# A change to a kernel

A Trainium2 kernel in raw Bass. Each change is traced through the code before it is run; then its result is given, and at the end why.

## The kernel

This version passes the check below. Parts that the changes do not touch are left out, as marked.

~~~python
from contextlib import ExitStack
import numpy as np
import concourse.bass as bass
from concourse import mybir
F32 = mybir.dt.float32
F32R = mybir.dt.float32r
BF16 = mybir.dt.bfloat16
U32 = mybir.dt.uint32
ALU = mybir.AluOpType
ACT = mybir.ActivationFunctionType
AX_X = mybir.AxisListType.X
P = 128
EPS = 1e-5
SENTINEL = -1.0e30
TAKEN = -3.0e30
EMPTIED = 8
class Queue:
    def __init__(self, engine):
        self.e, self.met = engine, {}
    def wait_ge(self, sem, value):
        if value > self.met.get(sem.name, 0):
            self.met[sem.name] = value
            self.e.wait_ge(sem, value)
class Steps:
    def __init__(self, sem):
        self.sem, self.n = sem, 0
    def up(self):
        self.n += 1
        return self.sem, 1
SUBS = 40
PLACES = {
# ... lines 32 to 35 left out
    "load_v": 109.8, "v_copy": 115, "c_done": 136.57, "ln1D": 136.7, "ln2D": 140.72, "d_turn": 142.5,
    "d_logits": 143.42, "d_top": 150.95, "d_pos": 156.45, "d_gate": 149.31, "d_up": 149.37, "d_down": 163.62,
}
MIX = ((51.52, 53.45, 53.91, 55.4, 56.05, 59.41, 60.15, 61.03, 61.08, 62.26, 63.45, 63.96),
       (73.98, 74.22, 77.05, 78.78, 79.1, 82.83, 83.06, 83.85, 86.15, 86.86, 88.53, 88.81))
HALF = {"A": (-0.5, 9.5), "C": (99.5, 109.5)}
HALF_PLACES = {
    "spread": {("A", 0): (1.59,), ("A", 1): (-2.87,),
        ("C", 0): (-1.7,), ("C", 1): (-1.08,)},
    "s1": {("A", 0): (1.69, 6.24, 8.42, 9.66), ("A", 1): (0.96, 3.42, 5.76, 7.15),
        ("C", 0): (2.56, 3.79, 4.09, 7.1), ("C", 1): (-0.38, 1.88, 5.7, 7.89)},
    "max_rows": {("A", 0): (11.65,), ("A", 1): (13.66,),
        ("C", 0): (9.14,), ("C", 1): (12.76,)},
    "s2": {("A", 0): (15.26, 18.69, 22.33, 23.76), ("A", 1): (14.1, 16.98, 19.59, 21.65),
        ("C", 0): (12.8, 16.47, 18.57, 20.85), ("C", 1): (16.36, 18.67, 20.41, 21.08)},
    "av": {("A", 0): (23.05, 28.47), ("A", 1): (21.92, 22.05),
        ("C", 0): (21.76, 22.06), ("C", 1): (20.41, 21.45)},
    "out_turn": {("A", 0): (34.65,), ("A", 1): (27.65,),
        ("C", 0): (27.38,), ("C", 1): (24.75,)},
}
W_MIX = tuple(10 * s + 1 + 2 * k for s in range(4) for k in range(3))
def pieces(NB, L, NE):
    halves = sorted((SUBS * b + HALF[kind][h], kind, b, h) for kind in "AC" for b in range(NB) for h in range(2))
    number = {u[1:]: i for i, u in enumerate(halves)}
    J = {}
    for _, kind, b, h in halves:
        J.setdefault((kind, b), len(J))
    placed = [(p, ("w_mix", i)) for i, p in enumerate(W_MIX)]
    for b in range(NB):
        for what, p in PLACES.items():
            piece = (what[:3], what[3], b) if what[:2] == "ln" else (what, b)
            placed.append((SUBS * b + p, piece))
        placed += [(SUBS * b + p, ("mix", b, n, e)) for n in range(2) for e, p in enumerate(MIX[n])]
        for kind in "AC":
            for h in range(2):
                job = (kind, b, J[kind, b], h, number[kind, b, h])
                for what, table in HALF_PLACES.items():
                    at = table[kind, h]
                    for i, p in enumerate(at):
                        placed.append((SUBS * b + HALF[kind][h] + p, (what, *job, i) if len(at) > 1 else (what, *job)))
    placed.sort(key=lambda v: v[0])
    yield from (piece for _, piece in placed)
    for e in range(NE + 2):
        if e < NE:
            yield ("e_turn", e)
        if 0 <= e - 1 < NE:
            yield ("e_gate", e - 1)
        if e >= 2:
            yield ("e_down", e - 2)
def build(nc, x_in, ctx_in, ctxT_in, wqT_in, wkvT_in, woT_in, qk_cols_in, bv_cols_in, bo_in, pw_in, uT_in,
          w1T_in, w2T_in, b2_in, rT_in, wg_in, wu_in, wd_in, wsgu_in, wsd_in, out_pad):
    NB, S, D = x_in.shape
    T = NB * S
    TILES = S // P
    DT = D // P
    H, HD = 16, D // 16
    PAIRS = H // 2
    HP = PAIRS // 2
    ROWS = P // 2
    L = w1T_in.shape[1]
    KR = 3
    NE = rT_in.shape[2]
    CAP = 128
    FH = wg_in.shape[2]
    FC = FH // 2
    ROW = D + NE + 1
    SLOTS = NE * CAP
    NXB = 5
    NU = 4
    K1, K2 = 3 * HD, 3 * HD + 2
    HB, HQ = 32, 4
    TERMS = ((0, 0), (1, 0), (0, 1))
    order = list(pieces(NB, L, NE))
    slots_dram = nc.dram_tensor("expert_slots", (SLOTS, ROW), F32, kind="Internal").ap()
    ctx = ExitStack()
    with ctx:
        def sb(name, shape, dt=F32):
            return ctx.enter_context(nc.sbuf_tensor(name, list(shape), dt))
        def ps(name):
            return ctx.enter_context(nc.psum_tensor(name, [P, 512], F32))
        def sem(name):
            return ctx.enter_context(nc.semaphore(name))
        def sems(name, n):
            return [sem(f"{name}{i}") for i in range(n)]
        identr = sb("identr", (P, P), F32R)
        ident = identr[:, :].bitcast(F32)
        before = sb("before", (P, P), BF16)
# ... lines 123 to 127 left out
        bv_cols = sb("bv_cols", (P, DT, 2))
        token_no = sb("token_no", (P, 1))
        expert_end = sb("expert_end", (P, NE))
        wq = [sb(f"wq_{p}", (P, DT, D), F32R) for p in "hl"]
# ... lines 132 to 146 left out
        X = [x_mem[:, i] for i in range(NXB)]
# ... lines 148 to 155 left out
        q_st = [sb(f"qst{i}", (P, HP, S), F32R) for i in range(3)]
        k_st = [sb(f"kst{i}", (P, HP, S), F32R) for i in range(3)]
        v_x = [sb(f"vx{i}", (P, TILES, H, HD + 1)) for i in range(2)]
        exps = sb("exps", (P, NU, 2, TILES, S))
        exps_flat = exps[:, :, :, :, :].rearrange("p i k t s -> p (i k t s)")
        b_raw = exps_flat[0:2, 0:D]
        out_sb = sb("out_sb", (P, 2, S))
        nm = [sb(f"nm{i}", (P, TILES, H // 2)) for i in range(2)]
        nmp = [sb(f"nmp{i}", (P, TILES, 2, 2, HP), F32R) for i in range(2)]
        mT_mem = sb("mT", (2 * 4 * HP + 16, S), F32R)
        mT = [mT_mem[32 * i:32 * i + 4 * HP] for i in range(2)]
        rsum = sb("rsum", (P, TILES, H // 2))
        stats = {k: sb(f"stats{k}", (P, 2, 6)) for k in "ARCD"}
        mv = {k: sb(f"mv{k}", (P, TILES, 2)) for k in "ARCD"}
        veps = {k: sb(f"veps{k}", (P, TILES)) for k in "ARCD"}
        rstd = {k: sb(f"rstd{k}", (P, TILES)) for k in "ARCD"}
        ctx_o = sb("ctx_o", (P, TILES, D))
        zb = sb("zb", (P, TILES, 3, L + 5))
        zr = sb("zr", (P, TILES, 3, L + 5))
        top = sb("top", (P, TILES, 3, 8))
        top3 = sb("top3", (P, TILES, 3, 8))
        zmask = zr[:, :, :, 0:L]
        zexp = sb("zexp", (P, TILES, 3, L))
        zsum = sb("zsum", (P, TILES, 3))
        Cw = [sb(f"C{i}", (P, TILES, 3, L)) for i in range(2)]
        row_mem = sb("row_mem", (P, TILES * ROW))
        row = row_mem[:, :].rearrange("p (t r) -> p t r", t=TILES)
        router_mem = sb("router_mem", (P, 2, DT, S))
        xdT = router_mem[:, 0]
        lmax = sb("lmax", (P, TILES))
        prob = sb("prob", (P, TILES, NE))
        psum_ = sb("psum_", (P, TILES))
        ptop = sb("ptop", (P, TILES, 8))
        prep = sb("prep", (P, TILES, NE))
        pmask = sb("pmask", (P, TILES, NE))
        pmask_bf = sb("pmask_bf", (P, TILES, NE), BF16)
        tsum = sb("tsum", (P, TILES))
        seen_cnt = [sb(f"seen_cnt{i}", (P, NE)) for i in range(2)]
        pos = prob
        sval = prep
        stop8 = sb("stop8", (P, TILES, 8))
        sidx = [sb(f"sidx{i}", (P, TILES, 8), U32) for i in range(2)]
        sT_a = router_mem[0:FC, 1]
        stage = [x_mem[:, NXB - 2:NXB, :, :].rearrange("p i t d -> p (i t d)"),
                 router_mem[:, :, :, :].rearrange("p a b s -> p (a b s)")]
        empty_rows = row[:, 0, :]
        NW, NX, NY = 3, 4, 3
        WGU = 2 * DT * FH
        ewgu = [exps_flat[:, i * WGU:(i + 1) * WGU].rearrange("p (u a f) -> p u a f", u=2, a=DT) for i in range(NW)]
        down_mem = [exps_flat[0:FC, NW * WGU + i * 2 * D:NW * WGU + (i + 1) * 2 * D].rearrange("p (a d) -> p a d", a=2)
                    for i in range(NW)]
        erow = [t[:, :, :].rearrange("p n s -> p (n s)")[:, i * ROW:(i + 1) * ROW].bitcast(F32)
                for t in q_st[0:2] for i in range(2)]
        eid = [sidx[0][:, 0, i:i + 1] for i in range(NX)]
        exT = [t[:, i, :].rearrange("p (a t) -> p a t", a=DT) for t in xhat for i in range(2)]
        ehid = [sT_a[:, :, i * P:(i + 1) * P] for i in range(2)]
        ey = [X[i][:, 0, :] for i in range(NY)]
        misc = ps("misc")
        mixp = [ps(f"mixp{i}") for i in range(2)]
        first, second = (ctx.enter_context(nc.psum_tensor(n, [P, 2, 512], F32)) for n in ("first", "second"))
        bank1, bank2 = ([mem[:, k, :] for k in range(2)] for mem in (first, second))
        attn_out = ps("attn_out")
        q_dram = nc.dram_tensor("q_parts", (2 * NB, 2, D, S), F32, kind="Internal").ap()
        k_dram = nc.dram_tensor("k_parts", (2, NB, 2, D, S), F32, kind="Internal").ap()
        c_w, c_init, c_add = sem("weights_in"), sem("slots_init"), sem("combine")
        c_stage = sems("stage_in", 2)
        c_x = sems("x_in", 2)
        c_ctxT, c_ctx = sem("ctxT_in"), sem("ctx_in")
        c_q, c_k, c_kc = sem("q_parts_out"), sem("k_parts_out"), sem("ctx_parts_out")
        c_spread = sems("spread_in", 3)
        c_m = sems("max_rows", 2)
        c_out = sems("out_store", 2)
        c_scat = sem("dispatch")
        c_gu, c_down = sems("gate_up_in", NW), sems("down_in", NW)
        c_er = sems("expert_rows", NX)
        p_const = sem("pool_const")
        p_c, p_v, p_xc, p_mask = (sem(f"pool_{n}") for n in ("ctx_lo", "v", "xc", "mask"))
        p_pow = {k: sem(f"pool_pow{k}") for k in "ARCD"}
        a_id, a_g, a_w, a_b = sem("act_ident"), sem("act_g"), sem("act_w"), sem("act_b")
        a_c, a_qt, a_k, a_q, a_v, a_ot, a_rt, a_ht, a_dt, a_ex = (
            sem(f"act_{n}") for n in ("ctx_hi", "qt_hi", "k_hi", "q_hi", "v", "ot_hi", "rt_hi", "ht_hi", "dt", "ex"))
        a_mT, a_e, a_out = (sem(f"act_{n}") for n in ("mT", "exp", "out"))
        a_z, a_gelu, a_c3, a_p, a_th, a_silu = (
            sem(f"act_{n}") for n in ("zexp", "gelu", "c3", "pexp", "tanh", "silu"))
        t_g, t_bo, t_kp, t_vp, t_qt, t_q, t_ot, t_o, t_rt, t_z, t_mix, t_c3, t_b2, t_ht = (
            sem(f"pe_{n}") for n in ("g", "bo", "k", "v", "qt", "q", "ot", "o", "rt", "z", "mix", "c3", "b2", "ht"))
        t_dt, t_lg, t_pos, t_gate, t_up, t_dn, t_et, t_eg, t_ed = (
            sem(f"pe_{n}") for n in ("dt", "logits", "pos", "gate", "up", "down", "e_turn", "e_gate", "e_down"))
        t_s1, t_mx, t_s2, t_av, t_out = (sem(f"pe_{n}") for n in ("s1", "mx", "s2", "av", "out"))
        v_zero, v_g, v_w, v_bo, v_b = (sem(f"dve_{n}") for n in ("zero", "g", "w", "bo", "b"))
        v_seq = sem("dve_seq")
        v_ve = {k: sem(f"dve_veps{k}") for k in "ARCD"}
        v_norm = {k: sem(f"dve_norm{k}") for k in "ARCD"}
        v_k, v_qt, v_q, v_ot, v_xo, v_rt, v_z, v_zd, v_C, v_mix, v_b2, v_ht = (
            sem(f"dve_{n}") for n in ("k", "qt", "q", "ot", "xo", "rt", "z", "zd", "C", "mix", "b2", "ht"))
        v_ld, v_mask, v_row, v_cnt, v_idx, v_h1, v_h2, v_xd, v_id, v_eh, v_ey = (
            sem(f"dve_{n}") for n in ("ldiff", "mask", "row", "cnt", "idx", "h1", "h2", "xd", "id", "eh", "ey"))
        v_max, v_nm, v_co = (sem(f"dve_{n}") for n in ("max", "nm", "co"))
        kv_srcs = [(wo, woT_in, DT * D), (wkv, wkvT_in, DT * 2 * D), (wq, wqT_in, DT * D)]
# ... lines 255 to 260 left out
        FIRST = len(kv_srcs)
        CHUNKS = len(chunks)
        HALVES = 4 * NB
        def q_parts_of(J):
            return sum(2 if kind == "A" else 1 for (kind, _), j in job_J.items() if j <= J)
        def out_rows(b):
            return out_pad[b * S:(b + 1) * S, :].rearrange("(t p) d -> p t d", p=P)
        def x_count(b):
            return 16 * (b // 2 + 1)
        def twice(v):
            return v.rearrange("(a d) -> a d", a=1).broadcast_to([2, D])
        def row_block(buf, k, r0, rows):
            return buf[ROWS * k + r0:ROWS * k + r0 + rows, :, :].bitcast(F32)
        def heads_of(src, h, k):
            return src[h * P:(h + 1) * P, :].rearrange("(n k r) s -> k r n s", k=2, r=HD)[k]
        def sync_program(sp):
            sp.e.dma_start(b_raw, twice(bo_in)).then_inc(c_w, 16)
            for dst, src in ((qk_cols[:, :, :], qk_cols_in), (bv_cols[:, :, :], bv_cols_in),
                             (b2[:, :], b2_in), (pw[:, :], pw_in), (uT[:, :], uT_in), (rT[:, :, :], rT_in),
                             (wsgu[:, :, :], wsgu_in), (wsd[:, :, :], wsd_in)):
                sp.e.dma_start(dst, src).then_inc(c_w, 16)
            def load_chunk(c):
                if c >= 2:
                    sp.wait_ge(v_w, c - 1)
                sp.e.dma_start(stage[c % 2][:, 0:chunks[c][2]], chunks[c][1]).then_inc(c_stage[c % 2], 16)
# ... lines 286 to 289 left out
            for what, *a in order:
# ... lines 291 to 298 left out
                elif what == "load_ctx":
                    b, = a
                    sp.wait_ge(p_c, b)
                    sp.wait_ge(p_v, min(NB, max(0, b - 3)))
                    sp.e.dma_start(ctxT[:, :, :], ctxT_in[b].rearrange("(a p) s -> p a s", p=P)).then_inc(c_ctxT, 16)
                elif what == "load_v":
                    b, = a
                    sp.wait_ge(p_c, min(NB, b + 4))
                    sp.wait_ge(p_v, b)
                    sp.e.dma_start(ctx_tok[:, :, :], ctx_in[b].rearrange("(t p) d -> p t d", p=P)).then_inc(c_ctx, 16)
# ... lines 309 to 321 left out
                elif what in ("store_A", "store_C"):
                    b, = a
                    J = job_J[what[-1], b]
# ... lines 325 to 359 left out
                elif what == "w_mix":
                    load_chunk(FIRST + a[0])
                    if emptied < NE:
                        sp.wait_ge(p_const, 1)
                        sp.e.dma_start(slots[:, emptied:emptied + EMPTIED, :],
                                       empty_rows.unsqueeze(1).broadcast_to([P, EMPTIED, ROW])).then_inc(c_init, 16)
                        emptied += EMPTIED
                        if emptied >= NE:
                            sp.e.dma_start(out_pad[T:T + CAP, :], empty_rows[:, 0:D]).then_inc(c_init, 16)
                elif what == "e_turn":
                    e, = a
                    if e == 0:
                        sp.wait_ge(t_av, 2 * HALVES)
                        sp.wait_ge(v_w, CHUNKS)
                        sp.wait_ge(c_scat, 256 * NB)
                        sp.wait_ge(c_out[0], 16 * (NB // 2))
                        sp.wait_ge(c_out[1], 16 * (NB // 2))
                        for n in range(NX):
                            sp.e.dma_start(erow[n], slots_dram[n * CAP:(n + 1) * CAP, :]).then_inc(c_er[n], 16)
                        for n in range(NW):
                            for u, w in enumerate((wg_in, wu_in)):
                                sp.e.dma_start(ewgu[n][:, u], w[n].rearrange("(a p) f -> p a f", p=P)).then_inc(
                                    c_gu[n], 16)
                            sp.e.dma_start(down_mem[n], wd_in[n].rearrange("(a p) d -> p a d", p=FC)).then_inc(
                                c_down[n], 16)
                elif what == "e_gate":
                    e = a[0] + NW
                    if e < NE:
                        sp.wait_ge(t_eg, e - NW + 1)
                        for u, w in enumerate((wg_in, wu_in)):
                            sp.e.dma_start(ewgu[e % NW][:, u], w[e].rearrange("(a p) f -> p a f", p=P)).then_inc(
                                c_gu[e % NW], 16)
                elif what == "e_down":
# ... lines 393 to 398 left out
                    if e < NE:
                        sp.wait_ge(v_ey, e - NX + 1)
                        sp.wait_ge(v_id, e - NX + 1)
                        sp.e.dma_start(erow[e % NX], slots_dram[e * CAP:(e + 1) * CAP, :]).then_inc(c_er[e % NX], 16)
            sp.wait_ge(c_add, 16 * NE)
            sp.wait_ge(c_init, 16 * (NE // EMPTIED + 1))
        def gpsimd_program(pool):
# ... lines 406 to 416 left out
            pool.e.memset(minus_half[:, :], -0.5).then_inc(*own.up())
            pool.e.iota(token_no[:, :], [[0, 1]], base=0, channel_multiplier=1,
                        allow_small_or_imprecise_dtypes=True).then_inc(*own.up())
            pool.e.memset(empty_rows, 0.0).then_inc(*own.up())
            pool.e.iota(expert_end[:, :], [[-CAP, NE]], base=SLOTS, channel_multiplier=0,
                        allow_small_or_imprecise_dtypes=True).then_inc(*own.up())
            pool.wait_ge(own.sem, own.n)
            pool.e.tensor_scalar(empty_rows[:, ROW - 1:ROW], token_no[:, :], float(T), None, ALU.add).then_inc(p_const, 1)
            pool.e.memset(low2[:, :], -1.0).then_inc(*own.up())
            pool.wait_ge(own.sem, own.n)
# ... lines 427 to 435 left out
            for what, *a in order:
# ... lines 437 to 443 left out
                elif what == "ln1":
                    kind, b = a
                    pool.wait_ge(v_ve[kind], b + 1)
                    pool.e.tensor_tensor(rstd[kind][:, :], veps[kind][:, :], minus_half[:, :],
                                         ALU.pow).then_inc(p_pow[kind], 1)
                elif what == "v_copy":
# ... lines 450 to 455 left out
                                       ctx_tok[:, :, :].rearrange("p t (h r) -> p t h r", h=H)).then_inc(p_v, 1)
                elif what == "c_done":
                    b, = a
                    pool.wait_ge(v_co, 2 * job_J["C", b] + 2)
                    pool.wait_ge(v_norm["C"], 2 * b + 2)
                    pool.e.tensor_tensor(X[b % NXB][:, :, :], X[b % NXB][:, :, :], ctx_o[:, :, :],
                                         ALU.add).then_inc(p_xc, 1)
                elif what == "d_top":
                    b, = a
                    pool.wait_ge(v_mask, b + 1)
                    pool.wait_ge(t_pos, b)
                    pool.e.tensor_copy(pmask_bf[:, :, :], pmask[:, :, :]).then_inc(p_mask, 1)
                elif what == "d_pos":
                    b, = a
                    pool.wait_ge(v_idx, b + 1)
                    pool.wait_ge(v_row, b + 1)
                    pool.wait_ge(v_norm["D"], 2 * b + 2)
                    pool.wait_ge(c_init, 16 * (NE // EMPTIED + 1))
                    for t in range(TILES):
                        for k in range(8):
                            pool.e.indirect_dma_start(
                                out=slots_dram, out_offset=bass.IndirectOffsetOnAxis(ap=sidx[b % 2][:, t, k:k + 1], axis=0),
                                in_=row[:, t, :], in_offset=None, bounds_check=SLOTS - 1,
                                oob_is_err=False).then_inc(c_scat, 16)
                elif what == "e_down":
                    e, = a
                    pool.wait_ge(v_ey, e + 1)
                    pool.wait_ge(v_id, e + 1)
                    pool.wait_ge(c_out[0], 16 * (NB // 2))
                    pool.wait_ge(c_out[1], 16 * (NB // 2))
                    pool.wait_ge(c_add, 16 * e)
                    pool.e.indirect_dma_start(
                        out=out_pad, out_offset=bass.IndirectOffsetOnAxis(ap=eid[e % NX], axis=0), in_=ey[e % NY],
                        in_offset=None, bounds_check=T + CAP - 1, oob_is_err=True, compute_op=ALU.add).then_inc(c_add, 16)
            pool.wait_ge(c_add, 16 * NE)
        def scalar_program(act):
# ... lines 492 to 494 left out
            def split_hi(c):
                act.wait_ge(c_stage[c % 2], 16 * (c // 2 + 1))
                act.e.copy(chunks[c][0][0], stage[c % 2][:, 0:chunks[c][2]]).then_inc(a_w, 1)
# ... lines 498 to 504 left out
            def hi(parts, sem_):
                act.e.copy(parts[0][:, :, :], misc[:, :].rearrange("p (a b) -> p a b", a=DT)).then_inc(sem_, 1)
            def hi_biased(parts, qk, sem_):
                for c in range(DT):
                    act.e.activation(parts[0][:, c, :], misc[:, c * S:(c + 1) * S], ACT.Identity,
                                     bias=qk_cols[:, qk, c:c + 1]).then_inc(sem_, 1)
            for what, *a in order:
# ... lines 512 to 537 left out
                elif what in ("q_proj", "c_turn"):
                    b, = a
                    J = job_J["A" if what == "q_proj" else "C", b]
# ... lines 541 to 547 left out
                elif what == "o_turn":
                    b, = a
                    act.wait_ge(t_ot, b + 1)
                    act.wait_ge(t_q, job_J["A", min(b + 1, NB - 1)] + 1)
                    hi(a_parts, a_ot)
                elif what == "r_turn":
# ... lines 554 to 593 left out
                elif what == "d_turn":
                    b, = a
                    act.wait_ge(t_dt, b + 1)
                    act.wait_ge(t_up, b)
                    act.wait_ge(v_w, CHUNKS)
                    act.e.copy(xdT[:, :, :], misc[:, :].rearrange("p (a b) -> p a b", a=DT)).then_inc(a_dt, 1)
                elif what == "d_logits":
                    b, = a
                    act.wait_ge(v_ld, b + 1)
                    act.e.activation(prob[:, :, :], prob[:, :, :], ACT.Exp).then_inc(a_p, 1)
                elif what == "d_gate":
                    b, = a
# ... lines 606 to 610 left out
                elif what == "e_turn":
# ... lines 612 to 615 left out
                    else:
                        act.wait_ge(t_q, HALVES // 2)
                        act.wait_ge(t_rt, NB)
                    act.e.copy(exT[e % 4], (misc, bank1[0])[e % 2][:, 0:D].rearrange("p (a t) -> p a t", a=DT)).then_inc(a_ex, 1)
                elif what == "e_gate":
                    e, = a
                    act.wait_ge(t_eg, e + 1)
                    act.wait_ge(t_ed, e - 1)
                    act.wait_ge(t_dn, NB)
                    v = mixp[e % 2][0:FC, :].rearrange("p (u f s) -> p u f s", u=2, f=2)
                    act.e.activation(ehid[e % 2], v[:, 0], ACT.Silu).then_inc(a_silu, 1)
        def vector_program(dve):
# ... lines 628 to 643 left out
            dve.e.scalar_tensor_tensor(b_rows[0:2, :], b_rows[0:2, :].bitcast(F32), low2[:, :], b_raw,
                                       ALU.mult, ALU.add).then_inc(v_b, 1)
            def split_lo(c):
                dve.wait_ge(a_w, c + 1)
                dve.e.tensor_tensor(chunks[c][0][1], stage[c % 2][:, 0:chunks[c][2]], chunks[c][0][0].bitcast(F32),
                                    ALU.subtract).then_inc(v_w, 1)
            for c in range(FIRST):
                split_lo(c)
            def lo(parts, sem_):
                dve.e.tensor_tensor(parts[1][:, :, :], misc[:, :].rearrange("p (a b) -> p a b", a=DT),
                                    parts[0][:, :, :].bitcast(F32), ALU.subtract).then_inc(sem_, 1)
            def lo_biased(parts, qk, sem_):
                for c in range(DT):
                    dve.e.scalar_tensor_tensor(parts[1][:, c, :], misc[:, c * S:(c + 1) * S], qk_cols[:, qk, c:c + 1],
                                               parts[0][:, c, :].bitcast(F32), ALU.add, ALU.subtract).then_inc(sem_, 1)
            for what, *a in order:
                if what == "w_mix":
                    split_lo(FIRST + a[0])
                elif what == "ln1":
# ... lines 663 to 670 left out
                    else:
                        dve.wait_ge(p_xc, b + 1)
                    st = stats[kind]
                    for t in range(TILES):
                        dve.e.bn_stats(st[:, t, :], src[:, t, :]).then_inc(*seq.up())
                    for t in range(TILES):
                        dve.wait_ge(v_seq, seq.n - 1)
                        dve.e.bn_aggr(mv[kind][:, t, :], st[:, t, :]).then_inc(*seq.up())
                    dve.wait_ge(v_seq, seq.n)
                    dve.e.tensor_scalar(veps[kind][:, :], mv[kind][:, :, 1], EPS, None, ALU.add).then_inc(v_ve[kind], 1)
                elif what == "ln2":
                    kind, b = a
                    src = X[b % NXB]
                    dve.wait_ge(p_pow[kind], b + 1)
                    if kind == "A":
                        dst = xhat[0]
                        dve.wait_ge(t_qt, b)
                        dve.wait_ge(t_q, job_J["C", min(b - 4, NB - 1)] + 1 if b >= 4 else 0)
                    elif kind == "R":
                        dst = xhat[1]
                        dve.wait_ge(t_rt, b)
                    elif kind == "C":
                        dst = xhat[0]
                        dve.wait_ge(t_qt, min(NB, b + 3))
                        dve.wait_ge(t_q, job_J["C", b - 1] + 1 if b else 0)
                    else:
                        dst = row
                        dve.wait_ge(c_scat, 256 * b)
                        dve.wait_ge(t_dt, b)
                        dve.wait_ge(c_init, 16 * (NE // EMPTIED + 1))
                    for t in range(TILES):
                        dve.e.tensor_scalar(dst[:, t, 0:D], src[:, t, :], mv[kind][:, t, 0:1], rstd[kind][:, t:t + 1],
                                            ALU.subtract, ALU.mult).then_inc(v_norm[kind], 1)
                elif what == "k_proj":
                    b, = a
                    dve.wait_ge(a_k, 2 * (b + 1))
                    lo_biased(k_nat, 1, v_k)
                elif what == "q_proj":
                    b, = a
                    dve.wait_ge(a_q, q_parts_of(job_J["A", b]))
# ... lines 711 to 727 left out
                elif what == "h_turn":
                    b, = a
                    dve.wait_ge(a_ht, b + 1)
                    lo(h_parts, v_ht)
                elif what == "s1":
                    kind, b, J, h, u, j = a
                    dve.wait_ge(t_s1, 4 * u + j + 1)
                    dve.e.tensor_reduce(nm[u % 2][:, :, 2 * j:2 * j + 2].rearrange("p t k -> p k t"),
                                        first[:, :, :].rearrange("p k (t s) -> p k t s", t=TILES), AX_X, ALU.max,
# ... lines 737 to 747 left out
                elif what == "out_turn":
# ... lines 749 to 756 left out
                    dve.e.tensor_tensor(
                        ctx_o[:, :, h * P:(h + 1) * P].rearrange("p t (h r) -> p t h r", r=HD), o[:, :, :, 0:HD],
                        rsum[:, :, :].unsqueeze(3).broadcast_to([P, TILES, H // 2, HD]), ALU.mult).then_inc(v_co, 1)
                elif what == "o_proj":
                    b, = a
# ... lines 762 to 770 left out
                elif what == "r_top":
# ... lines 772 to 789 left out
                    dve.wait_ge(a_z, b + 1)
                    dve.e.tensor_tensor(zexp[:, :, :, :], zexp[:, :, :, :], zmask[:, :, :, :], ALU.mult).then_inc(*seq.up())
                    dve.wait_ge(v_seq, seq.n)
                    dve.e.tensor_reduce(zsum[:, :, :], zexp[:, :, :, :], AX_X, ALU.add).then_inc(*seq.up())
# ... lines 794 to 797 left out
                    dve.e.tensor_tensor(Cw[b % 2][:, :, :, :], zexp[:, :, :, :],
                                        zsum[:, :, :].unsqueeze(3).broadcast_to([P, TILES, 3, L]),
                                        ALU.mult).then_inc(v_C, 1)
                elif what == "mix":
                    b, n, l = a
                    q = 2 * L * b + n * L + l
                    dve.wait_ge(t_mix, q + 1)
                    for t in range(TILES):
# ... lines 806 to 808 left out
                        if n == 0 and l == 0:
                            dve.wait_ge(v_C, b + 1)
                            dve.wait_ge(t_ht, b)
                            dve.wait_ge(a_id, 1)
                            dve.e.tensor_scalar(acc, src, c, None, ALU.mult).then_inc(v_mix, 1)
                        else:
                            if l == 0:
                                dve.wait_ge(v_b2, 2 * b + t + 1)
                            else:
                                dve.wait_ge(v_mix, 2 * (q - 1) + t + 1)
                            dve.e.scalar_tensor_tensor(acc, src, c, acc, ALU.mult, ALU.add).then_inc(v_mix, 1)
                elif what == "b2":
                    b, = a
# ... lines 822 to 825 left out
                elif what == "d_logits":
# ... lines 827 to 831 left out
                    dve.wait_ge(v_seq, seq.n)
                    dve.e.tensor_tensor(prob[:, :, :], lg, lmax[:, :].unsqueeze(2).broadcast_to([P, TILES, NE]),
                                        ALU.subtract).then_inc(v_ld, 1)
                elif what == "d_top":
                    b, = a
                    dve.wait_ge(a_p, b + 1)
                    dve.e.tensor_reduce(psum_[:, :], prob[:, :, :], AX_X, ALU.add).then_inc(*seq.up())
                    dve.wait_ge(v_seq, seq.n)
                    dve.e.reciprocal(psum_[:, :], psum_[:, :]).then_inc(*seq.up())
                    dve.wait_ge(v_seq, seq.n)
                    dve.e.tensor_tensor(prob[:, :, :], prob[:, :, :], psum_[:, :].unsqueeze(2).broadcast_to(
                        [P, TILES, NE]), ALU.mult).then_inc(*seq.up())
                    dve.wait_ge(v_seq, seq.n)
                    for t in range(TILES):
                        dve.e.max(ptop[:, t, :], prob[:, t, :]).then_inc(*seq.up())
                    dve.wait_ge(v_seq, seq.n)
                    for t in range(TILES):
                        dve.e.match_replace(out=prep[:, t, :], in_to_replace=ptop[:, t, :], in_values=prob[:, t, :],
                                            imm_value=-1.0).then_inc(*seq.up())
                    dve.e.tensor_reduce(tsum[:, :], ptop[:, :, :], AX_X, ALU.add).then_inc(*seq.up())
                    dve.wait_ge(v_seq, seq.n)
                    dve.wait_ge(p_mask, b)
                    dve.e.tensor_scalar(pmask[:, :, :], prep[:, :, :], 0.0, None, ALU.is_lt).then_inc(v_mask, 1)
                    dve.e.reciprocal(tsum[:, :], tsum[:, :]).then_inc(*seq.up())
                    dve.wait_ge(v_seq, seq.n)
                    dve.e.tensor_tensor(prob[:, :, :], prob[:, :, :], tsum[:, :].unsqueeze(2).broadcast_to(
                        [P, TILES, NE]), ALU.mult).then_inc(*seq.up())
                    for t in range(TILES):
                        dve.e.tensor_scalar(row[:, t, ROW - 1:ROW], token_no[:, :], float(b * S + t * P), None,
                                            ALU.add).then_inc(*seq.up())
                    dve.wait_ge(v_seq, seq.n)
                    dve.wait_ge(v_mask, b + 1)
                    dve.e.tensor_tensor(row[:, :, D:D + NE], prob[:, :, :], pmask[:, :, :], ALU.mult).then_inc(v_row, 1)
                elif what == "d_pos":
                    b, = a
                    old, new = seen_cnt[b % 2], seen_cnt[(b + 1) % 2]
                    dve.wait_ge(t_pos, b + 1)
                    dve.wait_ge(v_row, b + 1)
                    dve.wait_ge(v_cnt, b)
                    dve.wait_ge(p_mask, b + 1)
                    dve.e.tensor_tensor(pos[:, :, :], misc[:, 0:2 * NE].rearrange("p (t n) -> p t n", t=TILES),
                                        old[:, :].unsqueeze(1).broadcast_to([P, TILES, NE]), ALU.add).then_inc(*seq.up())
                    dve.e.tensor_tensor(new[:, :], misc[:, 2 * NE:3 * NE], old[:, :], ALU.add).then_inc(v_cnt, 1)
                    dve.wait_ge(v_seq, seq.n)
                    dve.e.scalar_tensor_tensor(pmask[:, :, :], pos[:, :, :], float(CAP), pmask[:, :, :], ALU.is_lt,
                                               ALU.mult).then_inc(*seq.up())
                    dve.e.tensor_tensor(sval[:, :, :], expert_end[:, :].unsqueeze(1).broadcast_to([P, TILES, NE]),
                                        pos[:, :, :], ALU.subtract).then_inc(*seq.up())
                    dve.wait_ge(v_seq, seq.n)
                    dve.e.tensor_tensor(sval[:, :, :], sval[:, :, :], pmask[:, :, :], ALU.mult).then_inc(*seq.up())
                    dve.wait_ge(v_seq, seq.n)
                    for t in range(TILES):
                        dve.e.max(stop8[:, t, :], sval[:, t, :]).then_inc(*seq.up())
                    dve.wait_ge(v_seq, seq.n)
                    dve.wait_ge(c_scat, 256 * (b - 1) if b else 0)
                    dve.e.tensor_scalar(sidx[b % 2][:, :, :], stop8[:, :, :], -1.0, float(SLOTS), ALU.mult,
                                        ALU.add).then_inc(v_idx, 1)
                elif what == "d_up":
                    b, = a
                    gv = misc[0:FC, :].rearrange("p (f s) -> p f s", f=2)
                    uv = bank1[0][0:FC, :].rearrange("p (f s) -> p f s", f=2)
                    dve.wait_ge(a_th, b + 1)
                    dve.e.scalar_tensor_tensor(sT_a[:, :, :], sT_a[:, :, :], 1.0, gv, ALU.add, ALU.mult).then_inc(v_h1, 1)
                    dve.wait_ge(v_h1, b + 1)
                    dve.wait_ge(t_up, b + 1)
                    dve.e.scalar_tensor_tensor(sT_a[:, :, :], sT_a[:, :, :], 0.5, uv, ALU.mult, ALU.mult).then_inc(v_h2, 1)
                elif what == "d_down":
                    b, = a
# ... lines 900 to 902 left out
                elif what == "e_turn":
                    e, = a
                    dve.wait_ge(c_er[e % NX], 16 * (e // NX + 1))
                    if e >= NX:
                        dve.wait_ge(c_add, 16 * (e - NX + 1))
                    dve.e.tensor_copy(eid[e % NX], erow[e % NX][:, ROW - 1:ROW]).then_inc(v_id, 1)
                elif what == "e_gate":
                    e, = a
                    v = mixp[e % 2][0:FC, :].rearrange("p (u f s) -> p u f s", u=2, f=2)
                    dve.wait_ge(a_silu, e + 1)
                    dve.e.tensor_tensor(ehid[e % 2], ehid[e % 2], v[:, 1], ALU.mult).then_inc(v_eh, 1)
                elif what == "e_down":
                    e, = a
# ... lines 916 to 918 left out
                    else:
                        dve.wait_ge(c_out[0], 16 * (NB // 2))
                        dve.wait_ge(c_out[1], 16 * (NB // 2))
                    dve.e.tensor_scalar(ey[e % NY], bank2[e % 2][:, 0:D], erow[e % NX][:, D + e:D + e + 1], None,
                                        ALU.mult).then_inc(v_ey, 1)
        def tensor_program(pe):
            free = {"misc": [], "first": []}
            def claim(bank, *marks):
                for s_, v_ in free[bank]:
                    pe.wait_ge(s_, v_)
                free[bank] = marks
            def product3(out, left, right, sem_):
                n = 0
                for i, j in TERMS:
                    for dt in range(DT):
                        m = pe.e.matmul(out, left[i][dt], right[j][dt], start=(n == 0), stop=(n == 3 * DT - 1))
                        n += 1
                m.then_inc(sem_, 1)
            def by_dt(parts, *at):
                return [[w[:, dt, at[0]] if at else w[:, dt, :] for dt in range(DT)] for w in parts]
            def turn(src, bank, sem_):
                v = bank[:, :].rearrange("p (a b) -> p a b", a=DT)
                for t in range(TILES):
                    for dt in range(DT):
                        m = pe.e.transpose(v[:, dt, t * P:(t + 1) * P], src[:, t, dt * P:(dt + 1) * P], ident)
                m.then_inc(sem_, 1)
# ... lines 945 to 956 left out
            for what, *a in order:
# ... lines 958 to 999 left out
                elif what == "s1":
# ... lines 1001 to 1003 left out
                    for t in range(TILES):
                        for k in range(2):
                            at = slice(ROWS * k, ROWS * k + K1)
                            m = pe.e.matmul(bank1[k][:, t * S:(t + 1) * S], q_st[u % 3][at, j, t * P:(t + 1) * P],
                                            k_st[u % 3][at, j, :], start=True, stop=True)
                    m.then_inc(t_s1, 1)
                elif what == "max_rows":
                    kind, b, J, h, u = a
# ... lines 1012 to 1119 left out
                    for t in range(TILES):
                        m = pe.e.matmul(misc[:, t * D:(t + 1) * D], c3T[:, t * P:(t + 1) * P], b2[:, :], start=True, stop=True)
                    m.then_inc(t_b2, 1)
                elif what == "h_turn":
                    b, = a
                    claim("misc", (v_ht, b + 1))
                    pe.wait_ge(a_gelu, b + 1)
                    turn(hid, misc, t_ht)
                elif what == "d_turn":
                    b, = a
                    claim("misc", (a_dt, b + 1))
                    pe.wait_ge(v_norm["D"], 2 * b + 2)
                    turn(row, misc, t_dt)
                elif what == "d_logits":
                    b, = a
                    claim("misc", (v_ld, b + 1))
                    pe.wait_ge(a_dt, b + 1)
                    for t in range(TILES):
                        for dt in range(DT):
                            m = pe.e.matmul(misc[:, t * NE:(t + 1) * NE], xdT[:, dt, t * P:(t + 1) * P], rT[:, dt, :],
                                            start=(dt == 0), stop=(dt == DT - 1))
                    m.then_inc(t_lg, 1)
                elif what == "d_pos":
                    b, = a
                    claim("misc", (v_cnt, b + 1))
                    pe.wait_ge(p_mask, b + 1)
                    for t in range(TILES):
                        pe.e.matmul(misc[:, t * NE:(t + 1) * NE], before[:, :], pmask_bf[:, t, :], start=True, stop=(t == 0))
                        if t:
                            pe.e.matmul(misc[:, NE:2 * NE], ones_bf[:, :], pmask_bf[:, 0, :], start=False, stop=True)
                    for t in range(TILES):
                        m = pe.e.matmul(misc[:, 2 * NE:3 * NE], ones_bf[:, :], pmask_bf[:, t, :], start=(t == 0),
# ... lines 1152 to 1181 left out
                elif what == "e_gate":
# ... lines 1183 to 1185 left out
                    pe.wait_ge(v_eh, e - 1)
                    pe.wait_ge(v_mix, 4 * L * NB)
                    for u in range(2):
                        for f in range(2):
# ... lines 1190 to 1216 left out
def kernel(**inputs):
# ... lines 1218 to 1220 left out
    def split_rows(w):
        return np.ascontiguousarray(w.reshape(-1, P, w.shape[1]).transpose(1, 0, 2))
    def mixture_rows(w):
        n, o, i = w.shape
        return np.ascontiguousarray(w.transpose(0, 2, 1).reshape(n, i // P, P, o).transpose(2, 0, 1, 3))
# ... lines 1226 to 1249 left out
    args = [nc.dram_tensor("in_" + n, v.shape, mybir.dt.from_np(v.dtype), kind="ExternalInput").ap()
            for n, v in arrays.items()]
    nb, s, d = a["x"].shape
    out = nc.dram_tensor("out", (nb * s + P, d), F32, kind="ExternalOutput").ap()
# ... lines 1254 to 1257 left out
~~~

## The check

Each version is built for the chip and then run in the instruction-level simulator with its race detector on. The run must end, and the outputs must be finite and agree with the reference within bounds. A version can fail by a data race, a semaphore race, a deadlock, NaN or inf, wrong values, a read of memory that it has not written, or a refusal by the build. The simulator fills memory that was never written with NaN and refuses most reads of bytes that still belong to an earlier tile. The race detector takes semaphore waits and drains, with what follows from them, as order. Queue order serves between TensorE's matmuls and transposes, except in the row-tile case below; on another engine it does not order a compute instruction's write after an earlier compute instruction's read, whatever the distance. It also counts as data races, when nothing orders them, two engines on one PSUM bank and 32-partition quadrant, reads included; two matmuls from different row tiles of one tiling mode into one bank and quadrant; and two Pool instructions in which different Q7 cores both read or both write the same 16 partitions, the cores being counted from each operand's start partition. A wait on an engine's compute instruction covers its earlier compute instructions. Most reads of SBUF or PSUM bytes last written under another tensor's name are refused, padding included.

## Change 1, to the kernel above

~~~diff
--- before.py
+++ after.py
@@ -53,6 +53,7 @@
     "out_turn": {("A", 0): (34.65,), ("A", 1): (27.65,),
         ("C", 0): (27.38,), ("C", 1): (24.75,)},
 }
+SCATTER = tuple(158.5 + 2.5 * i for i in range(16))
 W_MIX = tuple(10 * s + 1 + 2 * k for s in range(4) for k in range(3))
 def pieces(NB, L, NE):
     halves = sorted((SUBS * b + HALF[kind][h], kind, b, h) for kind in "AC" for b in range(NB) for h in range(2))
@@ -66,6 +67,7 @@
             piece = (what[:3], what[3], b) if what[:2] == "ln" else (what, b)
             placed.append((SUBS * b + p, piece))
         placed += [(SUBS * b + p, ("mix", b, n, e)) for n in range(2) for e, p in enumerate(MIX[n])]
+        placed += [(SUBS * b + p, ("scatter", b, i)) for i, p in enumerate(SCATTER)]
         for kind in "AC":
             for h in range(2):
                 job = (kind, b, J[kind, b], h, number[kind, b, h])
@@ -165,10 +167,11 @@
         mT_mem = sb("mT", (2 * 4 * HP + 16, S), F32R)
         mT = [mT_mem[32 * i:32 * i + 4 * HP] for i in range(2)]
         rsum = sb("rsum", (P, TILES, H // 2))
-        stats = {k: sb(f"stats{k}", (P, 2, 6)) for k in "ARCD"}
-        mv = {k: sb(f"mv{k}", (P, TILES, 2)) for k in "ARCD"}
-        veps = {k: sb(f"veps{k}", (P, TILES)) for k in "ARCD"}
-        rstd = {k: sb(f"rstd{k}", (P, TILES)) for k in "ARCD"}
+        norm_mem = sb("norm", (P, 4, 10 * TILES))
+        stats = {k: norm_mem[:, i, 0:6 * TILES].rearrange("p (t n) -> p t n", t=TILES) for i, k in enumerate("ARCD")}
+        mv = {k: norm_mem[:, i, 6 * TILES:8 * TILES].rearrange("p (t n) -> p t n", t=TILES) for i, k in enumerate("ARCD")}
+        veps = {k: norm_mem[:, i, 8 * TILES:9 * TILES] for i, k in enumerate("ARCD")}
+        rstd = {k: norm_mem[:, i, 9 * TILES:10 * TILES] for i, k in enumerate("ARCD")}
         ctx_o = sb("ctx_o", (P, TILES, D))
         zb = sb("zb", (P, TILES, 3, L + 5))
         zr = sb("zr", (P, TILES, 3, L + 5))
@@ -178,8 +181,7 @@
         zexp = sb("zexp", (P, TILES, 3, L))
         zsum = sb("zsum", (P, TILES, 3))
         Cw = [sb(f"C{i}", (P, TILES, 3, L)) for i in range(2)]
-        row_mem = sb("row_mem", (P, TILES * ROW))
-        row = row_mem[:, :].rearrange("p (t r) -> p t r", t=TILES)
+        row = [sb(f"row{i}", (P, TILES, ROW)) for i in range(2)]
         router_mem = sb("router_mem", (P, 2, DT, S))
         xdT = router_mem[:, 0]
         lmax = sb("lmax", (P, TILES))
@@ -198,7 +200,7 @@
         sT_a = router_mem[0:FC, 1]
         stage = [x_mem[:, NXB - 2:NXB, :, :].rearrange("p i t d -> p (i t d)"),
                  router_mem[:, :, :, :].rearrange("p a b s -> p (a b s)")]
-        empty_rows = row[:, 0, :]
+        empty_rows = row[0][:, 0, :]
         NW, NX, NY = 3, 4, 3
         WGU = 2 * DT * FH
         ewgu = [exps_flat[:, i * WGU:(i + 1) * WGU].rearrange("p (u a f) -> p u a f", u=2, a=DT) for i in range(NW)]
@@ -465,18 +467,20 @@
                     pool.wait_ge(v_mask, b + 1)
                     pool.wait_ge(t_pos, b)
                     pool.e.tensor_copy(pmask_bf[:, :, :], pmask[:, :, :]).then_inc(p_mask, 1)
-                elif what == "d_pos":
-                    b, = a
+                elif what == "s1":
+                    begun = 4 * a[4] + a[5] + 1
+                elif what == "scatter":
+                    b, i = a
+                    t, k = divmod(i, 8)
                     pool.wait_ge(v_idx, b + 1)
                     pool.wait_ge(v_row, b + 1)
                     pool.wait_ge(v_norm["D"], 2 * b + 2)
                     pool.wait_ge(c_init, 16 * (NE // EMPTIED + 1))
-                    for t in range(TILES):
-                        for k in range(8):
-                            pool.e.indirect_dma_start(
-                                out=slots_dram, out_offset=bass.IndirectOffsetOnAxis(ap=sidx[b % 2][:, t, k:k + 1], axis=0),
-                                in_=row[:, t, :], in_offset=None, bounds_check=SLOTS - 1,
-                                oob_is_err=False).then_inc(c_scat, 16)
+                    pool.wait_ge(t_s1, begun)
+                    pool.e.indirect_dma_start(
+                        out=slots_dram, out_offset=bass.IndirectOffsetOnAxis(ap=sidx[b % 2][:, t, k:k + 1], axis=0),
+                        in_=row[b % 2][:, t, :], in_offset=None, bounds_check=SLOTS - 1,
+                        oob_is_err=False).then_inc(c_scat, 16)
                 elif what == "e_down":
                     e, = a
                     pool.wait_ge(v_ey, e + 1)
@@ -694,8 +698,8 @@
                         dve.wait_ge(t_qt, min(NB, b + 3))
                         dve.wait_ge(t_q, job_J["C", b - 1] + 1 if b else 0)
                     else:
-                        dst = row
-                        dve.wait_ge(c_scat, 256 * b)
+                        dst = row[b % 2]
+                        dve.wait_ge(c_scat, 256 * (b - 1) if b else 0)
                         dve.wait_ge(t_dt, b)
                         dve.wait_ge(c_init, 16 * (NE // EMPTIED + 1))
                     for t in range(TILES):
@@ -857,11 +861,11 @@
                     dve.e.tensor_tensor(prob[:, :, :], prob[:, :, :], tsum[:, :].unsqueeze(2).broadcast_to(
                         [P, TILES, NE]), ALU.mult).then_inc(*seq.up())
                     for t in range(TILES):
-                        dve.e.tensor_scalar(row[:, t, ROW - 1:ROW], token_no[:, :], float(b * S + t * P), None,
+                        dve.e.tensor_scalar(row[b % 2][:, t, ROW - 1:ROW], token_no[:, :], float(b * S + t * P), None,
                                             ALU.add).then_inc(*seq.up())
                     dve.wait_ge(v_seq, seq.n)
                     dve.wait_ge(v_mask, b + 1)
-                    dve.e.tensor_tensor(row[:, :, D:D + NE], prob[:, :, :], pmask[:, :, :], ALU.mult).then_inc(v_row, 1)
+                    dve.e.tensor_tensor(row[b % 2][:, :, D:D + NE], prob[:, :, :], pmask[:, :, :], ALU.mult).then_inc(v_row, 1)
                 elif what == "d_pos":
                     b, = a
                     old, new = seen_cnt[b % 2], seen_cnt[(b + 1) % 2]
@@ -1129,7 +1133,7 @@
                     b, = a
                     claim("misc", (a_dt, b + 1))
                     pe.wait_ge(v_norm["D"], 2 * b + 2)
-                    turn(row, misc, t_dt)
+                    turn(row[b % 2], misc, t_dt)
                 elif what == "d_logits":
                     b, = a
                     claim("misc", (v_ld, b + 1))
~~~

### Trace

1. Hunks in order:
- `SCATTER`: 16 new places, 158.5 to 196.0 in steps of 2.5.
- `pieces`: adds `("scatter", b, i)` at `SUBS * b + p`.
- `stats`, `mv`, `veps` and `rstd` become slices of one SBUF tensor `norm`, (128, 4, 10*TILES).
- `row_mem` becomes two tensors, `row0` and `row1`.
- `empty_rows` is now in `row[0]`.
- Pool: the `d_pos` burst of 16 indirect DMAs becomes one per `scatter` piece, with a new wait `t_s1 >= begun`. The semaphore is still the single `c_scat`.
- DVE `ln2`, kind D: `dst = row[b % 2]`, and its wait drops from `256 * b` to `256 * (b - 1) if b else 0`.
- DVE `d_top` and PE `d_turn`: use `row[b % 2]`.

2. `norm` slices. With TILES = 2 (`TILES * D` fills a 512-column bank, and `divmod(i, 8)` over 16 scatters gives two tiles), each kind has 20 floats: stats 0..11, mv 12..15, veps 16..17, rstd 18..19. They are disjoint, and the four kinds lie at offsets 0, 20, 40 and 60. Every use has the old shape: `st[:, t, :]` is 6 wide, `mv[kind][:, :, 1]` is (P, 2), and `rstd[kind][:, t:t + 1]` is (P, 1). All begin at partition 0, with fp32 alignment. Each byte is written before it is read: `bn_stats`, `bn_aggr`, the add, then the Pool `pow` behind `v_ve`, then `ln2` behind `p_pow`. Nothing breaks here.

3. Space. One more `TILES * ROW` floats is added, less whatever padding the merge saves. The declarations are partly left out, so the total cannot be formed.

4. `empty_rows`: is anyone still reading row 0 when `ln2D` overwrites it? Pool writes it before `p_const`, and SP reads it with `c_init` increments. DVE waits `c_init, 16 * (NE // EMPTIED + 1)`, which is the full count, before writing `row[0]` for b = 0. `row[1]` needs no filling. `ln2D` writes columns 0..D-1. `d_top` writes column ROW-1, then waits `v_seq, seq.n`, then writes D..D+NE-1 and raises `v_row`. The scatter waits for `v_row` and `v_norm["D"]`, so it reads no unwritten column.

5. Can `begun` be unbound or form a cycle? The first `s1` piece stands near 0.46 (A, h = 1 of b = 0 is at 9.5 + 0.96 and h = 0 at -0.5 + 1.69 = 1.19; the former figure is wrong, the earliest is 1.19). The first scatter is at 158.5, so `begun` is bound. It names an `s1` piece earlier in the same `order`, and the increment is `m.then_inc(t_s1, 1)` per piece. For the last batch the scatters follow every `s1`, so `begun` reaches at most `4 * HALVES`, which is produced. Waiting on an earlier piece in the common order adds no backward edge in the printed lines. Part of PE's `s1` waits is left out.

6. Would `c_scat` deadlock? Scatter of batch b spans 40b+158.5 to 40b+196. `ln2D` of b is at 40b+140.72 and needs batches through b-2, whose last scatter is at 40(b-2)+196 = 40b+116. That lies earlier. `d_pos` of b, at 40b+156.45, needs the same count. With the old `256 * b`, `ln2D` would have needed a scatter at 40b+156, which is later; the drop avoids that cycle. The SP `e_turn` wait `c_scat, 256 * NB` is the final total, and all scatters precede the expert pieces.

7. Is `256 * (b - 1)` a count that only batches 0..b-2 can make? Take b = 2: DVE at 220.72 waits `c_scat >= 256` before writing `row[0]`, which batch 0's 16 DMAs read. Each of those raises `c_scat` by 16, so 256 is batch 0's full amount. Batch 1 also raises `c_scat`. Its scatters begin at 198.5, 201.0, ... so nine (198.5 to 218.5) stand before 220.72.

8. What gates batch 1's scatters? `v_idx >= 2`, `v_row >= 2`, `v_norm["D"] >= 4`, `c_init`, and `t_s1`. `v_idx` reaches 2 in DVE's `d_pos` of b = 1, at 196.45, where the wait is `c_scat, 256 * 0` = 0, so no wait is emitted. `ln2D` of b = 1 also waits 0. Thus no gate on batch 1 contains completion of batch 0. `t_s1` is PE progress; its printed neighbours name no `c_scat`.

9. Does the Pool queue order them instead? A SWDGE DMA posts +1 from all 16 SDMA engines, which finish independently. The Trainium skill (DMA: Bandwidth & Descriptors) says that when two DMAs in flight share one semaphore, a cumulative wait can pass before the earlier one has landed, because the later one's engine increments fill the count; it asks for one semaphore per in-flight slot. Example: 15 engines finish all 16 DMAs of batch 0 (240) and also a first DMA of batch 1 (15), and the slow engine has done one of its own: 256, with batch 0's `row[0]` still being read on that engine.

10. Was this open before? The old `ln2D` wait `256 * b` was the complete total of everything issued, since batch b's scatters depend on `v_norm["D"]` behind that wait. The old `d_pos` wait `256 * (b - 1)` was then already met, and `Queue.wait_ge` skipped it. So no partial count of `c_scat` was ever waited on before the change.

11. Middle and late trips. For b = 3 the wait is 512. Batch 2's scatters may start once `v_idx` reaches 3, which follows the wait 256 in `ln2D` of b = 2. Batches 1 and 2 are then both open while 512 is awaited. Every b from 2 to NB-1 repeats this. The code around it keeps parity semaphores for two-deep transfers (`c_x`, `c_out`, `c_stage`), whereas `c_scat` stays single. NB is not printed as a number, but waits such as `b - 4` and `min(NB, b + 4)` fit NB well above 2.

12. Does `d_pos` suffer likewise? For b = 2 its wait is 256 again, skipped because `met` holds 256, so `sidx[0]` leans on the same ambiguous count.

13. Remaining places. PE `turn(row[b % 2], misc, t_dt)` reads after `v_norm["D"] >= 2b+2`; `ln2D` of b waits `t_dt >= b`, which covers the turn of b-2. `eid` reuses `sidx[0]` only after `c_er`, behind SP's `c_scat, 256 * NB`. Indirect DMA from Pool with offsets in SBUF keeps its old form. These are sound.

14. Weighing. The one fault is the partial-count wait on `c_scat`: increments of batch b-1 and of batch b-2 can both meet it, and no printed line orders them. By timing batch 0 may well have landed, and values would then be right, but the check looks for order. The consequential overwrite of `row[b % 2]` against an indirect read is the same hole seen as data. The wait is met first, so the forecast is a semaphore race at `ln2D` of b = 2.

Verdict before the run: it fails with a semaphore race (chance of passing: 17 in 100).

### Result

The version failed with a semaphore race.

~~~text
SemaphoreRace: DVE (I-11762) waits for semaphore $119 dispatch >= 256, which can be met by Pool (I-3751) (incremented it to 16), Pool (I-3754) (incremented it to 32), Pool (I-3758) (incremented it to 48), Pool (I-3764) (incremented it to 64), Pool (I-3768) (incremented it to 80), Pool (I-3774) (incremented it to 96), Pool (I-3782) (incremented it to 112), Pool (I-3786) (incremented it to 128), Pool (I-3795) (incremented it to 144), Pool (I-3800) (incremented it to 160), Pool (I-3804) (incremented it to 176), Pool (I-3808) (incremented it to 192), Pool (I-3812) (incremented it to 208), Pool (I-3819) (incremented it to 224), Pool (I-3823) (incremented it to 240), Pool (I-3830) (incremented it to 256) and also by Pool (I-3804) (incremented it to 176), Pool (I-3808) (incremented it to 192), Pool (I-3812) (incremented it to 208), Pool (I-3819) (incremented it to 224), Pool (I-3823) (increment
~~~

## Trying a fix

Steps 7 to 9 found this: the message's semaphore $119 `dispatch` is `c_scat`, and DVE I-11762's 256 is the `ln2D` wait for b = 2. The message is cut. A semaphore per row parity is needed, also for step 12's `d_pos` wait and `e_turn`'s totals.

~~~diff
--- before.py
+++ after.py
@@ -228,5 +228,5 @@
         c_m = sems("max_rows", 2)
         c_out = sems("out_store", 2)
-        c_scat = sem("dispatch")
+        c_scat = sems("dispatch", 2)
         c_gu, c_down = sems("gate_up_in", NW), sems("down_in", NW)
         c_er = sems("expert_rows", NX)
@@ -374,5 +374,6 @@
                         sp.wait_ge(t_av, 2 * HALVES)
                         sp.wait_ge(v_w, CHUNKS)
-                        sp.wait_ge(c_scat, 256 * NB)
+                        sp.wait_ge(c_scat[0], 256 * ((NB + 1) // 2))
+                        sp.wait_ge(c_scat[1], 256 * (NB // 2))
                         sp.wait_ge(c_out[0], 16 * (NB // 2))
                         sp.wait_ge(c_out[1], 16 * (NB // 2))
@@ -481,5 +482,5 @@
                         out=slots_dram, out_offset=bass.IndirectOffsetOnAxis(ap=sidx[b % 2][:, t, k:k + 1], axis=0),
                         in_=row[b % 2][:, t, :], in_offset=None, bounds_check=SLOTS - 1,
-                        oob_is_err=False).then_inc(c_scat, 16)
+                        oob_is_err=False).then_inc(c_scat[b % 2], 16)
                 elif what == "e_down":
                     e, = a
@@ -700,5 +701,5 @@
                     else:
                         dst = row[b % 2]
-                        dve.wait_ge(c_scat, 256 * (b - 1) if b else 0)
+                        dve.wait_ge(c_scat[b % 2], 256 * (b // 2))
                         dve.wait_ge(t_dt, b)
                         dve.wait_ge(c_init, 16 * (NE // EMPTIED + 1))
@@ -888,5 +889,5 @@
                         dve.e.max(stop8[:, t, :], sval[:, t, :]).then_inc(*seq.up())
                     dve.wait_ge(v_seq, seq.n)
-                    dve.wait_ge(c_scat, 256 * (b - 1) if b else 0)
+                    dve.wait_ge(c_scat[b % 2], 256 * (b // 2))
                     dve.e.tensor_scalar(sidx[b % 2][:, :, :], stop8[:, :, :], -1.0, float(SLOTS), ALU.mult,
                                         ALU.add).then_inc(v_idx, 1)
~~~

Before batch b, its parity's semaphore has received exactly `256 * (b // 2)`, and batch b's own scatters follow that wait through `v_norm["D"]`. Each wait therefore counts everything that can have arrived. The risks are one more semaphore, a left-out use of `c_scat` as a single semaphore, and a data race between two batches' writes to `slots_dram`, now open together. Their slots should differ, so a pass is likely. Chance of passing: 87 in 100.

The patched version passed the check.

The run confirms the parity split of `c_scat` and that no left-out line needed it as one semaphore; it was not run on a chip. The patch cures the fault: `row0` and `row1` stay, the scatters stay spread out, two batches may still be open, and no overlap is given up. The `slots_dram` data race that the forecast feared did not show. The `d_pos` and `e_turn` hunks were not tested alone.

## Why change 1 failed

A wait for a count of DMA increments is safe only if every increment it did not count is ordered after the wait or after the increments it counted; those of the nine batch 1 scatters placed before 220.72 were ordered after neither. The Trainium skill's DMA page gives the chip's reason: engines finish independently. A chip can therefore overwrite `row[0]` while it is still being read (not run). Before the change, `ln2D` waited for everything issued, and batch b's scatters came behind it.

The trace in hindsight. The forecast of the trace was right, and by the real cause. Steps 7 to 9 decided it: nine batch 1 scatters (198.5 to 218.5) are placed before 220.72, no printed gate orders them after batch 0, and 240 + 15 + 1 = 256 recounts.

One false figure: step 5, "near 0.46"; the first `s1` is at -0.5 + 1.69 = 1.19, as that step itself corrects. Step 10 rightly explains the earlier protection.

Step 12's second hole, `sidx` behind the same count, is closed in the patched version by the parity wait. The pass also settles, for the check only, step 3's unformed space sum and step 5's doubt about PE's left-out `s1` waits. Step 8 likewise rested on Pool lines partly left out. The message bears it out, though it is cut before it names an increment of batch 1: its second list starts at I-3804, the eleventh of batch 0's sixteen, so part of that 256 must come from later scatters.

To carry over. When a change lets two batches of DMAs be in flight on one completion semaphore, check whether every increment that a wait does not count is ordered after the wait or after the increments it counts; if one is not, order it so or count each in-flight buffer on its own semaphore.
